# A change to a kernel

A Trainium2 kernel in raw Bass. Each change is traced through the code before it is run; then its result is given, and at the end why.

## The inputs

From the reference program:

~~~python
kernel_name = 'mk_cond_seq_d2_seqx_r4_29a394'
~~~

The reference program's inputs, by name, type and shape:

~~~text
x: float32 [16, 256, 256]
cond_2048: float32 [16, 512]
mask_BxSx1_fk1: float32 [16, 256, 1]
mask_BxS_ik0: int32 [16, 256]
L0_cond_ln_w: float32 [256]
L0_cond_ln_b: float32 [256]
L0_cond_Wq: float32 [256, 256]
L0_cond_bq: float32 [256]
L0_cond_Wk: float32 [256, 256]
L0_cond_bk: float32 [256]
L0_cond_Wv: float32 [256, 256]
L0_cond_bv: float32 [256]
L0_cond_W_emb: float32 [512, 512]
L0_cond_b_emb: float32 [512]
L0_cond_ln2_w: float32 [256]
L0_cond_ln2_b: float32 [256]
L0_cond_W_out: float32 [256, 256]
L0_cond_b_out: float32 [256]
L1_cond_norm_scale: float32 [256]
L1_cond_norm_bias: float32 [256]
L1_cond_Wq: float32 [256, 256]
L1_cond_bq: float32 [256]
L1_cond_Wk: float32 [256, 256]
L1_cond_bk: float32 [256]
L1_cond_Wv: float32 [256, 256]
L1_cond_bv: float32 [256]
L1_cond_film_emb_W: float32 [512, 512]
L1_cond_film_emb_b: float32 [512]
L1_cond_film_norm_scale: float32 [256]
L1_cond_film_norm_bias: float32 [256]
L1_cond_film_out_W: float32 [256, 256]
L1_cond_film_out_b: float32 [256]
~~~

## The kernel

This version passes the check below. Parts that the changes do not touch are left out, as marked.

~~~python
from contextlib import ExitStack
import concourse.bass as bass
from concourse import mybir
P = 128
ACT = mybir.ActivationFunctionType
ALU = mybir.AluOpType
F32 = mybir.dt.float32
F16 = mybir.dt.float16
I32 = mybir.dt.int32
AX_X = mybir.AxisListType.X
EPS = 1e-5
Z_SCALE = 256.0
W_SCALE = 64.0
G_SCALE = 64.0
QKV_SCALE = Z_SCALE * W_SCALE
OUT_SCALE = G_SCALE * W_SCALE * 2.0
MASK0 = 1.0e6
MASK1 = 1.0e30
BIG = 3.0e38
class Step:
    def __init__(self, base, front, layer=None):
        self.base, self.front, self.layer = base, front, layer
        self.static = layer is None
# ... lines 24 to 26 left out
        self.index = step.base + k
        self.parity = k % 2
        self.static = step.static
        self.exists = not step.static or 0 <= k < sequences * layers
        self.layer = k // sequences if step.static else step.layer
        self.sequence = self.index - self.layer * sequences
# ... lines 33 to 36 left out
def two_layers(nc, x, cond_t, mask0_row, mask1_row, mask0_col, mask1_col, identity, indicators,
               columns, rows, w_in, w_emb, w_out, out):
    B, S, D = x.shape
    L = w_in.shape[0]
    TE = w_emb.shape[1]
    T, C, EC = S // P, D // P, TE // P
    DH = (32, 16)
    HEADS = [D // d for d in DH]
    HC = [P // d for d in DH]
    N = T * D
    LAST = B * L
    assert T == 2 and C == 2 and L == 2 and B % 2 == 0
    x_dram = x.rearrange("b (t p) f -> p b t f", p=P)
    out_dram = out.rearrange("b (t p) f -> p b t f", p=P)
    mask_dram = nc.dram_tensor("mask_rows", (L, B, S), F32, kind="Internal").ap()
    ctx = ExitStack()
    with ctx:
        def sb(name, shape, dt=F32):
            return ctx.enter_context(nc.sbuf_tensor(name, shape, dt))
        def pair(name, shape, dt=F32):
            return [sb(f"{name}{i}", shape, dt) for i in range(2)]
        def bank(name):
            return ctx.enter_context(nc.psum_tensor(name, [P, 512], F32))
        def sem(name):
            return ctx.enter_context(nc.semaphore(name))
        x_all = sb("x_all", [P, B * N])
# ... lines 63 to 65 left out
        col = sb("col", [P, L * 18])
        w_raw = [sb(f"w_raw{l}", [P, C * 3 * D]) for l in range(L)]
        wo_raw = [sb(f"wo_raw{l}", [P, C * D]) for l in range(L)]
        bo = 2 * D
        wemb = [sb(f"wemb{l}", [P, EC * 2 * D]) for l in range(L)]
        row_b = [sb(f"row_b{l}", [P, 3 * D]) for l in range(L)]
        w_hi = [sb(f"w_hi{l}", [P, C * 3 * D], F16) for l in range(L)]
        w_lo = [sb(f"w_lo{l}", [P, C * 3 * D], F16) for l in range(L)]
        lnw = [sb(f"lnw{l}", [P, C]) for l in range(L)]
        wo_hi = [sb(f"wo_hi{l}", [P, C * D], F16) for l in range(L)]
        wo_lo = [sb(f"wo_lo{l}", [P, C * D], F16) for l in range(L)]
        ln_b = [sb(f"ln_b{l}", [P, C * P]) for l in range(L)]
        ck = [sb(f"ck{l}", [P, C]) for l in range(L)]
        bias_hi_lo = [sb(f"bias_hi_lo{l}", [P, 2 * D], F16) for l in range(L)]
        bias_row, bias_tmp = sb("bias_row", [64, 2 * D]), sb("bias_tmp", [64, 2 * D])
        sel_q = sb("sel_q", [P, P], F16)
        cond = sb("cond", [P, EC * B])
        cond_s = sb("cond_s", [P, EC * B])
        cond_t2 = sb("cond_t2", [P, EC * B])
        film = sb("film", [P, 4 * B])
# ... lines 86 to 88 left out
        m0r = sb("m0r", [B, S])
        m1r = sb("m1r", [B, S], I32)
        m_add = [sb(f"m_add{l}", [B, S]) for l in range(L)]
        neg_half = sb("neg_half", [P, T])
        x_stats, x_mv, x_rstd = pair("x_stats", [P, T * 6]), pair("x_mv", [P, T * 2]), pair("x_rstd", [P, T])
        x_ve, y_ve, x_nm, x_shift = (pair(n, [P, T]) for n in ("x_ve", "y_ve", "x_nm", "x_shift"))
        z, z_hi, z_lo = pair("z", [P, N]), pair("z_hi", [P, N], F16), pair("z_lo", [P, N], F16)
        m_row, k_add = pair("m_row", [P, S]), pair("k_add", [P, C * S])
# ... lines 97 to 114 left out
        ps_att = bank("ps_att")
        ps_y = [bank(f"ps_y{t}") for t in range(T)]
        const_in, cond_in, col_in, mask_in = map(sem, ("const_in", "cond_in", "col_in", "mask_in"))
        w_in_s = [sem(f"w_in{l}") for l in range(L)]
        w_late_in = [sem(f"w_late_in{l}") for l in range(L)]
        x_in = [sem(f"x_in{i}") for i in range(2)]
        m_row_in = [sem(f"m_row_in{i}") for i in range(2)]
        mask_rows_made, mask_rows_out = sem("mask_rows_made"), sem("mask_rows_out")
        ln_b_ready, lnw_ready, w_hi_made, w_ready = map(sem, ("ln_b_ready", "lnw_ready", "w_hi_made", "w_ready"))
        wo_hi_made, wo_ready = map(sem, ("wo_hi_made", "wo_ready"))
        rows_done, rows_made, rows_scaled, rows_split = map(sem, ("rows_done", "rows_made", "rows_scaled", "rows_split"))
        rows_ready, ck_done, ck_made, ck_ready = map(sem, ("rows_ready", "ck_done", "ck_made", "ck_ready"))
        film_done, film_made, film_mixed, item_col_ready = map(
            sem, ("film_done", "film_made", "film_mixed", "item_col_ready"))
        cond_tanh, cond_silu, vmask_made = map(sem, ("cond_tanh", "cond_silu", "vmask_made"))
        neg_half_made, sel_cleared, sel_made, ind_made, block_mask_made = map(
            sem, ("neg_half_made", "sel_cleared", "sel_made", "ind_made", "block_mask_made"))
        x_bn, x_stats_ready, x_powered, x_shift_ready, z_ready = map(
            sem, ("x_bn", "x_stats_ready", "x_powered", "x_shift_ready", "z_ready"))
# ... lines 134 to 138 left out
        k_rsum_ready, att_done, att_s_ready, att_t_done, att_t_ready = map(
            sem, ("k_rsum_ready", "att_done", "att_s_ready", "att_t_done", "att_t_ready"))
# ... lines 141 to 146 left out
        x_plus_ready, o_done, x_new, out_out = map(sem, ("x_plus_ready", "o_done", "x_new", "out_out"))
# ... lines 148 to 155 left out
        def steps(engine, run):
            for front in range(0, 6):
                run(Step(0, front))
            with engine.Fori(6, B - 1, 2) as r:
                for u in range(2):
                    run(Step(r, u, 0))
            for front in range(B, B + 6):
                run(Step(0, front))
            with engine.Fori(B + 6, LAST - 1, 2) as r:
                for u in range(2):
                    run(Step(r, u, 1))
            for front in range(LAST, LAST + 4):
                run(Step(0, front))
        def at(step, back):
            return Item(step, back, B, L)
        def part(tile, i, width=D):
            return tile[:, i * width:(i + 1) * width]
        @block.sync
        def _(sp):
            sp.dma_start(col[:, :], columns).then_inc(col_in, 16)
            sp.dma_start(w_raw[0][:, :].rearrange("p (c n) -> p c n", c=C),
                         w_in[0].rearrange("(c p) n -> p c n", p=P)).then_inc(w_in_s[0], 16)
            sp.dma_start(m0r[:, :], mask0_row).then_inc(mask_in, 16)
            sp.dma_start(m1r[:, :], mask1_row).then_inc(mask_in, 16)
            sp.dma_start(row_b[0][:, :], rows[0].partition_broadcast(P)).then_inc(w_in_s[0], 16)
            sp.wait_ge(mask_rows_made, L)
            for l in range(L):
                sp.dma_start(mask_dram[l], m_add[l][:, :]).then_inc(mask_rows_out, 16)
            sp.wait_ge(mask_rows_out, 16 * L)
            def step(s):
                m, done = at(s, 0), at(s, 4)
                if m.exists:
                    j, p = m.index, m.parity
                    if not m.first_two:
                        sp.wait_ge(k_add_ready, j - 1)
                    row = mask_dram[m.layer, m.sequence] if m.static else mask_dram[m.layer, bass.ds(m.sequence, 1), :].rearrange("a n -> (a n)")
                    sp.dma_start(m_row[p][:, :], row.partition_broadcast(P)).then_inc(m_row_in[p], 16)
                if s.static and s.front == 2:
                    with sp.Fori(2, B - 1, 2) as b:
                        for u in range(2):
                            sp.wait_ge(x_in[u], 8 * b)
                            sp.dma_start(x_all[:, bass.ds((b + u) * N, N)].rearrange("p (a t f) -> p a t f", a=1, t=T),
                                         x_dram[:, bass.ds(b + u, 1)]).then_inc(x_in[u], 16)
                if done.exists and done.layer == 1:
                    sp.wait_ge(x_new, done.index + 1)
                    sp.dma_start(out_dram[:, bass.ds(done.sequence, 1)],
                                 x_all[:, bass.ds(done.sequence * N, N)].rearrange("p (a t f) -> p a t f", a=1, t=T))\
                      .then_inc(out_out, 16)
            steps(sp, step)
            sp.wait_ge(out_out, 16 * B)
        @block.scalar
        def _(act):
# ... lines 208 to 211 left out
            act.dma_start(cond[:, :], cond_t).then_inc(cond_in, 16)
            act.dma_start(m0c[:, :], mask0_col).then_inc(cond_in, 16)
            act.dma_start(m1c[:, :], mask1_col).then_inc(cond_in, 16)
            for l in range(L):
                if l:
                    act.dma_start(w_raw[l][:, :].rearrange("p (c n) -> p c n", c=C),
                                  w_in[l].rearrange("(c p) n -> p c n", p=P)).then_inc(w_in_s[l], 16)
                    act.dma_start(row_b[l][:, :], rows[l].partition_broadcast(P)).then_inc(w_in_s[l], 16)
                act.dma_start(wo_raw[l][:, :].rearrange("p (c n) -> p c n", c=C),
                              w_out[l].rearrange("(c p) n -> p c n", p=P)).then_inc(w_late_in[l], 16)
                act.dma_start(wemb[l][:, :].rearrange("p (c n) -> p c n", c=EC),
                              w_emb[l].rearrange("(c p) n -> p c n", p=P)).then_inc(w_late_in[l], 16)
            def cond_half_tanh():
                act.wait_ge(cond_in, 48)
                nc.scalar.activation(cond_t2[:, :], cond[:, :], ACT.Tanh, scale=0.5).then_inc(cond_tanh, 1)
            def weights_high(l):
                W = 3 * D
                act.wait_ge(lnw_ready, l + 1)
                act.wait_ge(w_in_s[l], 32)
                for c in range(C):
                    last = nc.scalar.activation(part(w_hi[l], c, W), part(w_raw[l], c, W), ACT.Copy,
                                                scale=lnw[l][:, c:c + 1])
                last.then_inc(w_hi_made, 1)
            def out_weights_high(l):
                act.wait_ge(w_late_in[l], 32)
                nc.scalar.activation(wo_hi[l][:, :], wo_raw[l][:, :], ACT.Copy, scale=W_SCALE).then_inc(wo_hi_made, 1)
# ... lines 238 to 243 left out
            def exps_turned(a):
                j, p = a.index, a.parity
                act.wait_ge(eqt_done, j + 1)
                if not a.first_two:
                    act.wait_ge(y_done, j - 1)
                nc.scalar.activation(eq_t[p][:, :], ps_qy[:, :], ACT.Copy).then_inc(eq_t_ready, 1)
                act.wait_ge(ekr_done, j + 1)
                nc.scalar.activation(ek_row[p][:, :], ps_eo[:, :], ACT.Copy).then_inc(ek_row_ready, 1)
# ... lines 252 to 261 left out
            def exp_q(a):
                j, p = a.index, a.parity
                act.wait_ge(q_sub_ready, T * j + T)
                if not a.first_two:
                    act.wait_ge(eqt_done, j - 1)
                nc.scalar.activation(eq[p][:, :], q_sub[p][:, :], ACT.Exp, scale=1.0 / QKV_SCALE).then_inc(eq_ready, 1)
# ... lines 268 to 300 left out
            def v_masked(a, t):
                j, p = a.index, a.parity
                act.wait_ge(q_sub_ready, T * j + t + 1)
                if t == 0:
                    act.wait_ge(vcol_ready, j + 1)
                    if not a.first_two:
                        act.wait_ge(att_done, j - 1)
                nc.scalar.activation(part(v[p], t), ps_qv[t][:, D:2 * D], ACT.Copy, scale=vcol[p][:, t:t + 1])\
                  .then_inc(v_ready, 1)
            weights_high(0)
            def step(s):
                f, tz, pr, aa, o = (at(s, back) for back in range(5))
                if s.static and s.front == 2:
                    cond_half_tanh()
                    out_weights_high(0)
                if s.static and s.front == 4:
                    weights_high(1)
                if s.static and s.front == 5:
                    out_weights_high(1)
                if aa.exists:
                    exps_turned(aa)
                if tz.exists:
                    z_high(tz)
                if o.exists:
                    condition(o)
                if aa.exists and aa.layer == 1:
                    att_turned(aa)
                if o.exists:
                    g_high(o)
                if pr.exists:
                    v_masked(pr, 0)
                    exp_k(pr)
                if f.exists:
                    normalise(f)
                if pr.exists:
                    exp_q(pr)
                    v_masked(pr, 1)
            steps(act, step)
        @block.gpsimd
        def _(pool):
            pool.wait_ge(neg_half_made, 1)
            def indicators_in_place():
                pool.wait_ge(const_in, 32)
                first = 0
                for l in range(L):
                    for p in range(2):
                        for c in range(C):
                            base = c * (P + HC[l]) + P
                            last = pool.tensor_copy(att_e[l][p][:, base:base + HC[l]], head_ind[:, first:first + HC[l]])
                    first += HC[l]
                last.then_inc(ind_made, 1)
# ... lines 352 to 374 left out
            def v_columns(a):
                j, p = a.index, a.parity
                if a.starts_layer and a.layer == 0:
                    pool.wait_ge(vmask_made, 1)
                if not a.first_two:
                    pool.wait_ge(v_ready, T * (j - 1))
                first = a.sequence * 6 + 2 * C
                pool.tensor_copy(vcol[p][:, :], item_col[a.layer][:, bass.ds(first, T)]).then_inc(vcol_ready, 1)
# ... lines 383 to 400 left out
            def add_out_bias(a):
                j, p = a.index, a.parity
                if a.starts_layer:
                    pool.wait_ge(w_in_s[a.layer], 32)
                if a.layer == 0:
                    pool.wait_ge(x_in[p], 8 * (j - p) + 16)
                else:
                    pool.wait_ge(x_new, j - B + 1)
                if not a.first_two:
                    pool.wait_ge(x_new, j - 1)
                pool.tensor_tensor(x_plus[p][:, :].rearrange("p (t f) -> p t f", t=T),
# ... lines 412 to 414 left out
            def step(s):
                f, tz, o = at(s, 0), at(s, 1), at(s, 4)
                if o.exists:
                    y_normalise(o)
                    ab_columns(o)
                if f.exists:
                    x_scale(f)
                if o.exists:
                    add_out_bias(o)
                if f.exists:
                    k_addend(f)
                if tz.exists:
                    v_columns(tz)
                if s.static and s.front == 1:
                    indicators_in_place()
            steps(pool, step)
        @block.vector
        def _(dve):
            vec = nc.vector
            def constants():
                vec.memset(neg_half[:, :], -0.5).then_inc(neg_half_made, 1)
                for l in range(L):
                    vec.memset(bias_hi_lo[l][:, :], 0.0)
                vec.memset(sel_q[:, :], 0.0).then_inc(sel_cleared, 1)
                dve.wait_ge(sel_cleared, 1)
                for r in (0, 32):
                    last = vec.memset(sel_q[r:r + 1, :], Z_SCALE)
                last.then_inc(sel_made, 1)
            def mask_rows():
                dve.wait_ge(mask_in, 32)
                vec.tensor_scalar(m_add[0][:, :], m0r[:, :], -1.0, MASK0 * QKV_SCALE, ALU.add, ALU.mult)\
                   .then_inc(mask_rows_made, 1)
                vec.tensor_scalar(m_add[1][:, :], m1r[:, :], 1.0, -MASK1, ALU.is_equal, ALU.mult)\
                   .then_inc(mask_rows_made, 1)
            def block_masks():
                dve.wait_ge(const_in, 32)
                first = 0
                for l in range(L):
                    last = vec.tensor_copy(block_mask[l][:, :].rearrange("p (h d) -> p h d", d=DH[l]),
                                           head_ind[:, first:first + HC[l]].unsqueeze(2).to_broadcast([P, HC[l], DH[l]]))
                    first += HC[l]
                last.then_inc(block_mask_made, 1)
            def value_masks():
                dve.wait_ge(cond_in, 48)
                for t in range(T):
                    it = [item_col[l][:, :].rearrange("p (b k) -> p k b", k=6)[:, 2 * C + t, :] for l in range(L)]
                    vec.tensor_scalar(it[0], m0c[:, t * B:(t + 1) * B], 1.0 / QKV_SCALE, None, ALU.mult)
                    last = vec.tensor_scalar(it[1], m1c[:, t * B:(t + 1) * B], 1.0, 1.0 / QKV_SCALE,
                                             ALU.not_equal, ALU.mult)
                last.then_inc(vmask_made, 1)
            def ln_bias(l):
                dve.wait_ge(col_in, 16)
                for c in range(C):
                    b = col[:, 18 * l + 2 + c:18 * l + 3 + c]
                    last = vec.tensor_copy(ln_b[l][:, c * P:(c + 1) * P], b.to_broadcast([P, P]))
                last.then_inc(ln_b_ready, 1)
            def weight_scale(l):
                vec.tensor_scalar(lnw[l][:, :], col[:, 18 * l:18 * l + C], W_SCALE, None, ALU.mult).then_inc(lnw_ready, 1)
            def layer_weights(l):
                W = 3 * D
                dve.wait_ge(w_hi_made, l + 1)
                for c in range(C):
                    last = vec.scalar_tensor_tensor(part(w_lo[l], c, W), part(w_raw[l], c, W), lnw[l][:, c:c + 1],
                                                    part(w_hi[l], c, W), ALU.mult, ALU.subtract)
                last.then_inc(w_ready, 1)
            def out_weights(l):
                dve.wait_ge(wo_hi_made, l + 1)
                vec.scalar_tensor_tensor(wo_lo[l][:, :], wo_raw[l][:, :], W_SCALE, wo_hi[l][:, :],
                                         ALU.mult, ALU.subtract).then_inc(wo_ready, 1)
            def k_bias(l, bank):
                dve.wait_ge(ck_done, l + 1)
                vec.tensor_tensor(ck[l][:, :], bank[:, 0:C], col[:, 18 * l + 4:18 * l + 6], ALU.add).then_inc(ck_made, 1)
                dve.wait_ge(ck_made, l + 1)
                vec.tensor_scalar(ck[l][:, :], ck[l][:, :], QKV_SCALE, None, ALU.mult).then_inc(ck_ready, 1)
            def row_biases(l, bank):
                dve.wait_ge(rows_done, l + 1)
                if l:
                    dve.wait_ge(rows_ready, l)
                vec.tensor_tensor(bias_row[:, 0:2 * D], bank[0:64, :], row_b[l][0:64, 0:2 * D], ALU.add)\
                   .then_inc(rows_made, 1)
                dve.wait_ge(rows_made, l + 1)
                vec.tensor_scalar(bias_tmp[:, :], bias_row[:, :], W_SCALE, None, ALU.mult).then_inc(rows_scaled, 1)
                dve.wait_ge(rows_scaled, l + 1)
                vec.tensor_copy(bias_hi_lo[l][0:64, :], bias_tmp[:, :]).then_inc(rows_split, 1)
                dve.wait_ge(rows_split, l + 1)
                vec.tensor_tensor(bias_hi_lo[l][32:64, :], bias_tmp[32:64, :], bias_hi_lo[l][32:64, :],
                                  ALU.subtract).then_inc(rows_ready, 1)
            def silu_cond():
                dve.wait_ge(cond_tanh, 1)
                vec.scalar_tensor_tensor(cond_s[:, :], cond_t2[:, :], 1.0, cond[:, :], ALU.add, ALU.mult)\
                   .then_inc(cond_silu, 1)
            def film_columns(l, bank, first):
                base = 18 * l
                dve.wait_ge(film_done, l + 1)
                if l:
                    dve.wait_ge(item_col_ready, l)
                for e in range(2 * C):
                    last = vec.tensor_scalar(film[:, e * B:(e + 1) * B], bank[:, first + e * B:first + (e + 1) * B], 0.5,
                                             col[:, base + 6 + e:base + 7 + e], ALU.mult, ALU.add)
                last.then_inc(film_made, 1)
                dve.wait_ge(film_made, l + 1)
                it = item_col[l][:, :].rearrange("p (b k) -> p k b", k=6)
                for c in range(C):
                    l2w, l2b = col[:, base + 10 + c:base + 11 + c], col[:, base + 12 + c:base + 13 + c]
                    vec.tensor_scalar(it[:, 2 * c, :], film[:, c * B:(c + 1) * B], 1.0, l2w, ALU.add, ALU.mult)
                    last = vec.tensor_scalar(it[:, 2 * c + 1, :], film[:, c * B:(c + 1) * B], 1.0, l2b, ALU.add, ALU.mult)
                last.then_inc(film_mixed, 1)
                dve.wait_ge(film_mixed, l + 1)
                for c in range(C):
                    last = vec.tensor_tensor(it[:, 2 * c + 1, :], it[:, 2 * c + 1, :],
                                             film[:, (C + c) * B:(C + c + 1) * B], ALU.add)
                last.then_inc(item_col_ready, 1)
            def x_statistics(a):
                j, p = a.index, a.parity
                if a.layer == 0:
                    dve.wait_ge(x_in[p], 8 * (j - p) + 16)
                else:
                    dve.wait_ge(x_new, j - B + 1)
                for t in range(T):
                    last = vec.bn_stats(x_stats[p][:, 6 * t:6 * t + 6], x_all[:, bass.ds(a.sequence * N + t * D, D)])
                last.then_inc(x_bn, 1)
            def x_aggregate(a):
                j, p = a.index, a.parity
                free = [] if a.first_two else [(x_shift_ready, j - 1)]
                wait_apart(dve, a, (x_bn, j + 1), *free)
                for t in range(T):
                    last = vec.bn_aggr(x_mv[p][:, 2 * t:2 * t + 2], x_stats[p][:, 6 * t:6 * t + 6])
                last.then_inc(x_stats_ready, 1)
# ... lines 543 to 547 left out
            def k_shift(a):
                j, p = a.index, a.parity
                free = [] if a.first_two else [(ek_ready, j - 1)]
                wait_apart(dve, a, (k_done, j + 1), (k_add_ready, j + 1), *free)
                for c in range(C):
                    last = vec.tensor_tensor_reduce(out=part(k_neg[p], c), in0=part(ps_zk, c), in1=part(k_add[p], c),
                                                    scale=-1.0 / QKV_SCALE, scalar=BIG, op0=ALU.add, op1=ALU.min,
                                                    accum_out=k_neg_max[p][:, c:c + 1])
                last.then_inc(k_neg_ready, 1)
            def q_maximum(a, t):
                j, p, l = a.index, a.parity, a.layer
                dve.wait_ge(qv_done[t], j + 1)
                q = ps_qv[t][:, 0:D].rearrange("p (h d) -> p h d", d=DH[l])
                vec.tensor_reduce(q_max[p][:, t * 16:t * 16 + HEADS[l]], q, AX_X, ALU.max).then_inc(q_max_ready, 1)
            def q_shift(a, t):
                j, p, l = a.index, a.parity, a.layer
                dve.wait_ge(q_max_ready, T * j + t + 1)
                if t == 0 and not a.first_two:
                    dve.wait_ge(eq_ready, j - 1)
                q = ps_qv[t][:, 0:D].rearrange("p (h d) -> p h d", d=DH[l])
                q_m = q_max[p][:, t * 16:t * 16 + HEADS[l]]
                vec.tensor_tensor(part(q_sub[p], t).rearrange("p (h d) -> p h d", d=DH[l]), q,
                                  q_m.unsqueeze(2).to_broadcast([P, HEADS[l], DH[l]]), ALU.subtract)\
                   .then_inc(q_sub_ready, 1)
# ... lines 572 to 587 left out
            def y_views(a):
                W = P + HC[a.layer]
# ... lines 590 to 631 left out
            def residual(a):
                j = a.index
                dve.wait_ge(o_done, j + 1)
                dve.wait_ge(x_plus_ready, j + 1)
                vec.scalar_tensor_tensor(x_all[:, bass.ds(a.sequence * N, N)], ps_eo[:, :], 1.0 / OUT_SCALE,
                                         x_plus[a.parity][:, :], ALU.mult, ALU.add).then_inc(x_new, 1)
            constants()
            ln_bias(0)
            for l in range(L):
                weight_scale(l)
            mask_rows()
            layer_weights(0)
            def step(s):
                f, tz, pr, aa, o = (at(s, back) for back in range(5))
                if aa.exists:
                    k_sums(aa)
                if f.exists:
                    x_statistics(f)
                    x_aggregate(f)
                if s.static and s.front == 0:
                    k_bias(0, ps_y[0])
                    row_biases(0, ps_att)
                    block_masks()
                    value_masks()
                if pr.exists:
                    q_maximum(pr, 0)
                    q_shift(pr, 0)
                if tz.exists:
                    z_low(tz)
                if aa.exists:
                    att_scale(aa)
                if o.exists:
                    gate(o)
                if pr.exists:
                    q_maximum(pr, 1)
                if o.exists:
                    g_low(o)
                if aa.exists:
                    y_sums(aa)
                    y_divide(aa)
                    y_statistics(aa)
                    y_aggregate(aa)
                if pr.exists:
                    q_shift(pr, 1)
                if o.exists:
                    residual(o)
                if tz.exists:
                    k_shift(tz)
                if s.static and s.front == 2:
                    silu_cond()
                    out_weights(0)
                    film_columns(0, ps_y[0], 0)
                if s.static and s.front == 3:
                    ln_bias(1)
                    row_biases(1, ps_att)
                if s.static and s.front == 4:
                    k_bias(1, ps_att)
                    film_columns(1, ps_att, 64)
                    layer_weights(1)
                if s.static and s.front == 5:
                    out_weights(1)
            steps(dve, step)
        @block.tensor
        def _(pe):
            mm, turn = nc.tensor.matmul, nc.tensor.transpose
            W = 3 * D
            def row_bias_products(l, bank):
                pe.wait_ge(w_in_s[l], 32)
                pe.wait_ge(ln_b_ready, l + 1)
                if l:
                    pe.wait_ge(att_s_ready, 1)
                for c in range(C):
                    last = mm(bank[:, :], ln_b[l][:, c * P:(c + 1) * P], w_raw[l][:, c * W + D:(c + 1) * W],
                              start=(c == 0), stop=(c == C - 1))
                last.then_inc(rows_done, 1)
            def k_bias_products(l, bank):
                if l:
                    pe.wait_ge(rows_ready, l + 1)
                    pe.wait_ge(att_s_ready, 2)
                for d in range(C):
                    for c in range(C):
                        last = mm(bank[:, d:d + 1], w_raw[l][:, c * W + d * P:c * W + (d + 1) * P],
                                  ln_b[l][:, c * P:c * P + 1], start=(c == 0), stop=(c == C - 1))
                last.then_inc(ck_done, 1)
            def film_products(l, bank, first):
                pe.wait_ge(w_late_in[l], 32)
                pe.wait_ge(cond_silu, 1)
                pe.wait_ge(ck_made, l + 1)
                for e in range(2 * C):
                    for c in range(EC):
                        last = mm(bank[:, first + e * B:first + (e + 1) * B],
                                  wemb[l][:, c * 2 * D + e * P:c * 2 * D + (e + 1) * P],
                                  cond_s[:, c * B:(c + 1) * B], start=(c == 0), stop=(c == EC - 1))
                last.then_inc(film_done, 1)
            def turn_z(a):
                j, p = a.index, a.parity
                pe.wait_ge(z_ready, j + 1)
                if not (a.static and a.index == 0):
                    pe.wait_ge(k_neg_ready, j)
                for c in range(C):
                    for t in range(T):
                        last = turn(ps_zk[:, c * S + t * P:c * S + (t + 1) * P],
                                    z[p][:, t * D + c * P:t * D + (c + 1) * P], ident[:, :])
                last.then_inc(zt_done, 1)
# ... lines 736 to 784 left out
            def attend(a):
                j, p, l = a.index, a.parity, a.layer
                pe.wait_ge(ek_row_ready, j + 1)
                pe.wait_ge(v_ready, T * j + T)
                if a.static and a.index == 0:
                    pe.wait_ge(rows_ready, 1)
                elif a.static and a.index == 1:
                    pe.wait_ge(rows_ready, 2)
                elif a.static and a.index == 2:
                    pe.wait_ge(item_col_ready, 2)
                if not (a.static and a.index == 0):
                    if a.after_layer1:
                        pe.wait_ge(att_t_ready, j - B)
# ... lines 798 to 810 left out
            def attention_out(a):
                j, p, l = a.index, a.parity, a.layer
                E = P + HC[l]
# ... lines 814 to 850 left out
                                      start=(n == 0), stop=(n == 3 * C - 1))
                            n += 1
                last.then_inc(o_done, 1)
            row_bias_products(0, ps_att)
            k_bias_products(0, ps_y[0])
            pe.wait_ge(const_in, 32)
            def step(s):
                tz, pr, aa, o = (at(s, back) for back in range(1, 5))
                if pr.exists:
                    project_qv(pr, 0)
                if aa.exists:
                    turn_exps(aa)
                if tz.exists:
                    turn_z(tz)
                if o.exists:
                    turn_y(o)
                if aa.exists:
                    attend(aa)
                turns = aa.exists and aa.layer == 1
                if pr.exists:
                    project_qv(pr, 1, (lambda: turn_att(aa)) if turns else None)
                elif turns:
                    turn_att(aa)
                if aa.exists:
                    attention_out(aa)
                if tz.exists:
                    project_k(tz)
                if o.exists:
                    project_out(o)
                if s.static and s.front == 2:
                    film_products(0, ps_y[0], 0)
                if s.static and s.front == 3:
                    row_bias_products(1, ps_att)
                if s.static and s.front == 4:
                    k_bias_products(1, ps_att)
                    film_products(1, ps_att, 64)
            steps(pe, step)
def kernel(**inputs):
    import numpy as np
# ... lines 890 to 892 left out
    P, B, S = 128, f["x"].shape[0], f["x"].shape[1]
# ... lines 894 to 900 left out
    def column(a):
        return a.reshape(-1, P).T
# ... lines 903 to 922 left out
    aps = {n: nc.dram_tensor(f"in_{n}", a.shape, mybir.dt.from_np(a.dtype), kind="ExternalInput").ap()
           for n, a in arrays.items()}
    out = nc.dram_tensor("out_0", f["x"].shape, F32, kind="ExternalOutput").ap()
# ... lines 926 to 929 left out
~~~

## The check

Each version is built for the chip and then run in the instruction-level simulator with its race detector on. The run must end, and the outputs must be finite and agree with the reference within bounds. A version can fail by a data race, a semaphore race, a deadlock, NaN or inf, wrong values, a read of memory that it has not written, or a refusal by the build. The simulator fills memory that was never written with NaN and refuses most reads of bytes that still belong to an earlier tile. The race detector takes semaphore waits and drains, with what follows from them, as order. Queue order serves between TensorE's matmuls and transposes, except in the row-tile case below; on another engine it does not order a compute instruction's write after an earlier compute instruction's read, whatever the distance. It also counts as data races, when nothing orders them, two engines on one PSUM bank and 32-partition quadrant, reads included; two matmuls from different row tiles of one tiling mode into one bank and quadrant; and two Pool instructions in which different Q7 cores both read or both write the same 16 partitions, the cores being counted from each operand's start partition. A wait on an engine's compute instruction covers its earlier compute instructions. Most reads of SBUF or PSUM bytes last written under another tensor's name are refused, padding included.

## Change 1, to the kernel above

~~~diff
--- before.py
+++ after.py
@@ -77,7 +77,7 @@
         ln_b = [sb(f"ln_b{l}", [P, C * P]) for l in range(L)]
         ck = [sb(f"ck{l}", [P, C]) for l in range(L)]
         bias_hi_lo = [sb(f"bias_hi_lo{l}", [P, 2 * D], F16) for l in range(L)]
-        bias_row, bias_tmp = sb("bias_row", [64, 2 * D]), sb("bias_tmp", [64, 2 * D])
+        bias_row = sb("bias_row", [64, 2 * D])
         sel_q = sb("sel_q", [P, P], F16)
         cond = sb("cond", [P, EC * B])
         cond_s = sb("cond_s", [P, EC * B])
@@ -90,6 +90,7 @@
         m1r = sb("m1r", [B, S], I32)
         m_add = [sb(f"m_add{l}", [B, S]) for l in range(L)]
         neg_half = sb("neg_half", [P, T])
+        act_first = sb("act_first", [P, T])
         x_stats, x_mv, x_rstd = pair("x_stats", [P, T * 6]), pair("x_mv", [P, T * 2]), pair("x_rstd", [P, T])
         x_ve, y_ve, x_nm, x_shift = (pair(n, [P, T]) for n in ("x_ve", "y_ve", "x_nm", "x_shift"))
         z, z_hi, z_lo = pair("z", [P, N]), pair("z_hi", [P, N], F16), pair("z_lo", [P, N], F16)
@@ -116,13 +117,14 @@
         ps_y = [bank(f"ps_y{t}") for t in range(T)]
         const_in, cond_in, col_in, mask_in = map(sem, ("const_in", "cond_in", "col_in", "mask_in"))
         w_in_s = [sem(f"w_in{l}") for l in range(L)]
+        rows_in = [sem(f"rows_in{l}") for l in range(L)]
         w_late_in = [sem(f"w_late_in{l}") for l in range(L)]
-        x_in = [sem(f"x_in{i}") for i in range(2)]
+        x_in = [sem(f"x_in{i}") for i in range(4)]
         m_row_in = [sem(f"m_row_in{i}") for i in range(2)]
         mask_rows_made, mask_rows_out = sem("mask_rows_made"), sem("mask_rows_out")
         ln_b_ready, lnw_ready, w_hi_made, w_ready = map(sem, ("ln_b_ready", "lnw_ready", "w_hi_made", "w_ready"))
         wo_hi_made, wo_ready = map(sem, ("wo_hi_made", "wo_ready"))
-        rows_done, rows_made, rows_scaled, rows_split = map(sem, ("rows_done", "rows_made", "rows_scaled", "rows_split"))
+        rows_done, rows_made, rows_split = map(sem, ("rows_done", "rows_made", "rows_split"))
         rows_ready, ck_done, ck_made, ck_ready = map(sem, ("rows_ready", "ck_done", "ck_made", "ck_ready"))
         film_done, film_made, film_mixed, item_col_ready = map(
             sem, ("film_done", "film_made", "film_mixed", "item_col_ready"))
@@ -172,12 +174,18 @@
             return tile[:, i * width:(i + 1) * width]
         @block.sync
         def _(sp):
-            sp.dma_start(col[:, :], columns).then_inc(col_in, 16)
-            sp.dma_start(w_raw[0][:, :].rearrange("p (c n) -> p c n", c=C),
-                         w_in[0].rearrange("(c p) n -> p c n", p=P)).then_inc(w_in_s[0], 16)
-            sp.dma_start(m0r[:, :], mask0_row).then_inc(mask_in, 16)
-            sp.dma_start(m1r[:, :], mask1_row).then_inc(mask_in, 16)
-            sp.dma_start(row_b[0][:, :], rows[0].partition_broadcast(P)).then_inc(w_in_s[0], 16)
+            def load(tile, source, sem):
+                sp.dma_start(tile, source).then_inc(sem, 16)
+            def load_chunked(tile, source, chunks, sem):
+                load(tile[:, :].rearrange("p (c n) -> p c n", c=chunks), source.rearrange("(c p) n -> p c n", p=P), sem)
+            def load_sequences(first, n, sem):
+                load(x_all[:, first * N:(first + n) * N].rearrange("p (a t f) -> p a t f", a=n, t=T),
+                     x_dram[:, first:first + n], sem)
+            load(col[:, :], columns, col_in)
+            load(m0r[:, :], mask0_row, mask_in)
+            load(m1r[:, :], mask1_row, mask_in)
+            load_chunked(w_raw[0], w_in[0], C, w_in_s[0])
+            load(row_b[0][:, :], rows[0].partition_broadcast(P), rows_in[0])
             sp.wait_ge(mask_rows_made, L)
             for l in range(L):
                 sp.dma_start(mask_dram[l], m_add[l][:, :]).then_inc(mask_rows_out, 16)
@@ -188,14 +196,23 @@
                     j, p = m.index, m.parity
                     if not m.first_two:
                         sp.wait_ge(k_add_ready, j - 1)
-                    row = mask_dram[m.layer, m.sequence] if m.static else mask_dram[m.layer, bass.ds(m.sequence, 1), :].rearrange("a n -> (a n)")
+                    if m.static:
+                        row = mask_dram[m.layer, m.sequence]
+                    else:
+                        row = mask_dram[m.layer, bass.ds(m.sequence, 1), :].rearrange("a n -> (a n)")
                     sp.dma_start(m_row[p][:, :], row.partition_broadcast(P)).then_inc(m_row_in[p], 16)
+                if s.static and s.front == 0:
+                    load_chunked(wo_raw[0], w_out[0], C, w_late_in[0])
+                    load_chunked(wemb[0], w_emb[0], EC, w_late_in[0])
+                if s.static and s.front == 1:
+                    load_sequences(2, 4, x_in[2])
                 if s.static and s.front == 2:
-                    with sp.Fori(2, B - 1, 2) as b:
-                        for u in range(2):
-                            sp.wait_ge(x_in[u], 8 * b)
-                            sp.dma_start(x_all[:, bass.ds((b + u) * N, N)].rearrange("p (a t f) -> p a t f", a=1, t=T),
-                                         x_dram[:, bass.ds(b + u, 1)]).then_inc(x_in[u], 16)
+                    load_chunked(w_raw[1], w_in[1], C, w_in_s[1])
+                    load(row_b[1][:, :], rows[1].partition_broadcast(P), rows_in[1])
+                if s.static and s.front == 3:
+                    load_sequences(6, B - 6, x_in[3])
+                    load_chunked(wo_raw[1], w_out[1], C, w_late_in[1])
+                    load_chunked(wemb[1], w_emb[1], EC, w_late_in[1])
                 if done.exists and done.layer == 1:
                     sp.wait_ge(x_new, done.index + 1)
                     sp.dma_start(out_dram[:, bass.ds(done.sequence, 1)],
@@ -212,26 +229,18 @@
             act.dma_start(cond[:, :], cond_t).then_inc(cond_in, 16)
             act.dma_start(m0c[:, :], mask0_col).then_inc(cond_in, 16)
             act.dma_start(m1c[:, :], mask1_col).then_inc(cond_in, 16)
-            for l in range(L):
-                if l:
-                    act.dma_start(w_raw[l][:, :].rearrange("p (c n) -> p c n", c=C),
-                                  w_in[l].rearrange("(c p) n -> p c n", p=P)).then_inc(w_in_s[l], 16)
-                    act.dma_start(row_b[l][:, :], rows[l].partition_broadcast(P)).then_inc(w_in_s[l], 16)
-                act.dma_start(wo_raw[l][:, :].rearrange("p (c n) -> p c n", c=C),
-                              w_out[l].rearrange("(c p) n -> p c n", p=P)).then_inc(w_late_in[l], 16)
-                act.dma_start(wemb[l][:, :].rearrange("p (c n) -> p c n", c=EC),
-                              w_emb[l].rearrange("(c p) n -> p c n", p=P)).then_inc(w_late_in[l], 16)
+            act.wait_ge(neg_half_made, 1)
+            nc.scalar.activation(act_first[:, :], neg_half[:, :], ACT.Exp)
             def cond_half_tanh():
                 act.wait_ge(cond_in, 48)
                 nc.scalar.activation(cond_t2[:, :], cond[:, :], ACT.Tanh, scale=0.5).then_inc(cond_tanh, 1)
             def weights_high(l):
                 W = 3 * D
                 act.wait_ge(lnw_ready, l + 1)
-                act.wait_ge(w_in_s[l], 32)
-                for c in range(C):
-                    last = nc.scalar.activation(part(w_hi[l], c, W), part(w_raw[l], c, W), ACT.Copy,
-                                                scale=lnw[l][:, c:c + 1])
-                last.then_inc(w_hi_made, 1)
+                act.wait_ge(w_in_s[l], 16)
+                for c in range(C):
+                    nc.scalar.activation(part(w_hi[l], c, W), part(w_raw[l], c, W), ACT.Copy,
+                                         scale=lnw[l][:, c:c + 1]).then_inc(w_hi_made, 1)
             def out_weights_high(l):
                 act.wait_ge(w_late_in[l], 32)
                 nc.scalar.activation(wo_hi[l][:, :], wo_raw[l][:, :], ACT.Copy, scale=W_SCALE).then_inc(wo_hi_made, 1)
@@ -307,16 +316,8 @@
                         act.wait_ge(att_done, j - 1)
                 nc.scalar.activation(part(v[p], t), ps_qv[t][:, D:2 * D], ACT.Copy, scale=vcol[p][:, t:t + 1])\
                   .then_inc(v_ready, 1)
-            weights_high(0)
             def step(s):
                 f, tz, pr, aa, o = (at(s, back) for back in range(5))
-                if s.static and s.front == 2:
-                    cond_half_tanh()
-                    out_weights_high(0)
-                if s.static and s.front == 4:
-                    weights_high(1)
-                if s.static and s.front == 5:
-                    out_weights_high(1)
                 if aa.exists:
                     exps_turned(aa)
                 if tz.exists:
@@ -335,10 +336,27 @@
                 if pr.exists:
                     exp_q(pr)
                     v_masked(pr, 1)
+                if s.static and s.front == 0:
+                    weights_high(0)
+                    cond_half_tanh()
+                if s.static and s.front == 2:
+                    out_weights_high(0)
+                if s.static and s.front == 3:
+                    weights_high(1)
+                if s.static and s.front == B:
+                    out_weights_high(1)
             steps(act, step)
         @block.gpsimd
         def _(pool):
             pool.wait_ge(neg_half_made, 1)
+            def row_bias_pairs(l):
+                pool.wait_ge(sel_made, 1)
+                pool.wait_ge(rows_made, l + 1)
+                pool.tensor_scalar(bias_hi_lo[l][0:64, :], bias_row[:, :], W_SCALE, 1.0, ALU.mult, ALU.mult)\
+                    .then_inc(rows_split, 1)
+                pool.wait_ge(rows_split, l + 1)
+                pool.scalar_tensor_tensor(bias_hi_lo[l][32:64, :], bias_row[32:64, :], W_SCALE,
+                                          bias_hi_lo[l][32:64, :], ALU.mult, ALU.subtract).then_inc(rows_ready, 1)
             def indicators_in_place():
                 pool.wait_ge(const_in, 32)
                 first = 0
@@ -401,11 +419,8 @@
             def add_out_bias(a):
                 j, p = a.index, a.parity
                 if a.starts_layer:
-                    pool.wait_ge(w_in_s[a.layer], 32)
-                if a.layer == 0:
-                    pool.wait_ge(x_in[p], 8 * (j - p) + 16)
-                else:
-                    pool.wait_ge(x_new, j - B + 1)
+                    pool.wait_ge(rows_in[a.layer], 16)
+                pool.wait_ge(x_stats_ready, j + 1)
                 if not a.first_two:
                     pool.wait_ge(x_new, j - 1)
                 pool.tensor_tensor(x_plus[p][:, :].rearrange("p (t f) -> p t f", t=T),
@@ -426,16 +441,19 @@
                 if tz.exists:
                     v_columns(tz)
                 if s.static and s.front == 1:
+                    row_bias_pairs(0)
                     indicators_in_place()
+                if s.static and s.front == 3:
+                    row_bias_pairs(1)
             steps(pool, step)
         @block.vector
         def _(dve):
             vec = nc.vector
             def constants():
                 vec.memset(neg_half[:, :], -0.5).then_inc(neg_half_made, 1)
+                vec.memset(sel_q[:, :], 0.0).then_inc(sel_cleared, 1)
                 for l in range(L):
                     vec.memset(bias_hi_lo[l][:, :], 0.0)
-                vec.memset(sel_q[:, :], 0.0).then_inc(sel_cleared, 1)
                 dve.wait_ge(sel_cleared, 1)
                 for r in (0, 32):
                     last = vec.memset(sel_q[r:r + 1, :], Z_SCALE)
@@ -472,8 +490,8 @@
                 vec.tensor_scalar(lnw[l][:, :], col[:, 18 * l:18 * l + C], W_SCALE, None, ALU.mult).then_inc(lnw_ready, 1)
             def layer_weights(l):
                 W = 3 * D
-                dve.wait_ge(w_hi_made, l + 1)
-                for c in range(C):
+                for c in range(C):
+                    dve.wait_ge(w_hi_made, C * l + c + 1)
                     last = vec.scalar_tensor_tensor(part(w_lo[l], c, W), part(w_raw[l], c, W), lnw[l][:, c:c + 1],
                                                     part(w_hi[l], c, W), ALU.mult, ALU.subtract)
                 last.then_inc(w_ready, 1)
@@ -488,28 +506,22 @@
                 vec.tensor_scalar(ck[l][:, :], ck[l][:, :], QKV_SCALE, None, ALU.mult).then_inc(ck_ready, 1)
             def row_biases(l, bank):
                 dve.wait_ge(rows_done, l + 1)
+                dve.wait_ge(rows_in[l], 16)
                 if l:
                     dve.wait_ge(rows_ready, l)
-                vec.tensor_tensor(bias_row[:, 0:2 * D], bank[0:64, :], row_b[l][0:64, 0:2 * D], ALU.add)\
+                vec.tensor_tensor(bias_row[:, :], bank[0:64, :], row_b[l][0:64, 0:2 * D], ALU.add)\
                    .then_inc(rows_made, 1)
-                dve.wait_ge(rows_made, l + 1)
-                vec.tensor_scalar(bias_tmp[:, :], bias_row[:, :], W_SCALE, None, ALU.mult).then_inc(rows_scaled, 1)
-                dve.wait_ge(rows_scaled, l + 1)
-                vec.tensor_copy(bias_hi_lo[l][0:64, :], bias_tmp[:, :]).then_inc(rows_split, 1)
-                dve.wait_ge(rows_split, l + 1)
-                vec.tensor_tensor(bias_hi_lo[l][32:64, :], bias_tmp[32:64, :], bias_hi_lo[l][32:64, :],
-                                  ALU.subtract).then_inc(rows_ready, 1)
             def silu_cond():
                 dve.wait_ge(cond_tanh, 1)
                 vec.scalar_tensor_tensor(cond_s[:, :], cond_t2[:, :], 1.0, cond[:, :], ALU.add, ALU.mult)\
                    .then_inc(cond_silu, 1)
-            def film_columns(l, bank, first):
+            def film_columns(l, bank):
                 base = 18 * l
                 dve.wait_ge(film_done, l + 1)
                 if l:
                     dve.wait_ge(item_col_ready, l)
                 for e in range(2 * C):
-                    last = vec.tensor_scalar(film[:, e * B:(e + 1) * B], bank[:, first + e * B:first + (e + 1) * B], 0.5,
+                    last = vec.tensor_scalar(film[:, e * B:(e + 1) * B], bank[:, e * B:(e + 1) * B], 0.5,
                                              col[:, base + 6 + e:base + 7 + e], ALU.mult, ALU.add)
                 last.then_inc(film_made, 1)
                 dve.wait_ge(film_made, l + 1)
@@ -526,9 +538,9 @@
                 last.then_inc(item_col_ready, 1)
             def x_statistics(a):
                 j, p = a.index, a.parity
-                if a.layer == 0:
-                    dve.wait_ge(x_in[p], 8 * (j - p) + 16)
-                else:
+                if a.static and j in (0, 1, 2):
+                    dve.wait_ge(x_in[j], 16)
+                if a.layer == 1:
                     dve.wait_ge(x_new, j - B + 1)
                 for t in range(T):
                     last = vec.bn_stats(x_stats[p][:, 6 * t:6 * t + 6], x_all[:, bass.ds(a.sequence * N + t * D, D)])
@@ -636,11 +648,10 @@
                 vec.scalar_tensor_tensor(x_all[:, bass.ds(a.sequence * N, N)], ps_eo[:, :], 1.0 / OUT_SCALE,
                                          x_plus[a.parity][:, :], ALU.mult, ALU.add).then_inc(x_new, 1)
             constants()
-            ln_bias(0)
             for l in range(L):
+                ln_bias(l)
                 weight_scale(l)
             mask_rows()
-            layer_weights(0)
             def step(s):
                 f, tz, pr, aa, o = (at(s, back) for back in range(5))
                 if aa.exists:
@@ -649,10 +660,11 @@
                     x_statistics(f)
                     x_aggregate(f)
                 if s.static and s.front == 0:
-                    k_bias(0, ps_y[0])
-                    row_biases(0, ps_att)
                     block_masks()
                     value_masks()
+                    k_bias(0, ps_y[0])
+                if s.static and s.front == 1:
+                    layer_weights(0)
                 if pr.exists:
                     q_maximum(pr, 0)
                     q_shift(pr, 0)
@@ -677,18 +689,22 @@
                     residual(o)
                 if tz.exists:
                     k_shift(tz)
+                if s.static and s.front == 1:
+                    row_biases(0, ps_att)
+                    silu_cond()
                 if s.static and s.front == 2:
-                    silu_cond()
+                    film_columns(0, ps_y[0])
+                if s.static and s.front == 3:
                     out_weights(0)
-                    film_columns(0, ps_y[0], 0)
-                if s.static and s.front == 3:
-                    ln_bias(1)
                     row_biases(1, ps_att)
                 if s.static and s.front == 4:
                     k_bias(1, ps_att)
-                    film_columns(1, ps_att, 64)
                     layer_weights(1)
                 if s.static and s.front == 5:
+                    dve.wait_ge(x_in[3], 16)
+                if s.static and s.front == B:
+                    film_columns(1, ps_att)
+                if s.static and s.front == B + 1:
                     out_weights(1)
             steps(dve, step)
         @block.tensor
@@ -696,9 +712,8 @@
             mm, turn = nc.tensor.matmul, nc.tensor.transpose
             W = 3 * D
             def row_bias_products(l, bank):
-                pe.wait_ge(w_in_s[l], 32)
-                pe.wait_ge(ln_b_ready, l + 1)
                 if l:
+                    pe.wait_ge(w_in_s[l], 16)
                     pe.wait_ge(att_s_ready, 1)
                 for c in range(C):
                     last = mm(bank[:, :], ln_b[l][:, c * P:(c + 1) * P], w_raw[l][:, c * W + D:(c + 1) * W],
@@ -706,20 +721,25 @@
                 last.then_inc(rows_done, 1)
             def k_bias_products(l, bank):
                 if l:
-                    pe.wait_ge(rows_ready, l + 1)
                     pe.wait_ge(att_s_ready, 2)
+                else:
+                    pe.wait_ge(w_in_s[l], 16)
+                    pe.wait_ge(ln_b_ready, L)
                 for d in range(C):
                     for c in range(C):
                         last = mm(bank[:, d:d + 1], w_raw[l][:, c * W + d * P:c * W + (d + 1) * P],
                                   ln_b[l][:, c * P:c * P + 1], start=(c == 0), stop=(c == C - 1))
                 last.then_inc(ck_done, 1)
-            def film_products(l, bank, first):
+            def film_products(l, bank):
                 pe.wait_ge(w_late_in[l], 32)
                 pe.wait_ge(cond_silu, 1)
-                pe.wait_ge(ck_made, l + 1)
+                if l:
+                    pe.wait_ge(att_s_ready, B - 2)
+                else:
+                    pe.wait_ge(ck_made, 1)
                 for e in range(2 * C):
                     for c in range(EC):
-                        last = mm(bank[:, first + e * B:first + (e + 1) * B],
+                        last = mm(bank[:, e * B:(e + 1) * B],
                                   wemb[l][:, c * 2 * D + e * P:c * 2 * D + (e + 1) * P],
                                   cond_s[:, c * B:(c + 1) * B], start=(c == 0), stop=(c == EC - 1))
                 last.then_inc(film_done, 1)
@@ -786,12 +806,12 @@
                 j, p, l = a.index, a.parity, a.layer
                 pe.wait_ge(ek_row_ready, j + 1)
                 pe.wait_ge(v_ready, T * j + T)
-                if a.static and a.index == 0:
-                    pe.wait_ge(rows_ready, 1)
-                elif a.static and a.index == 1:
-                    pe.wait_ge(rows_ready, 2)
-                elif a.static and a.index == 2:
-                    pe.wait_ge(item_col_ready, 2)
+                if a.static and a.index in (0, 1):
+                    pe.wait_ge(rows_made, a.index + 1)
+                if a.static and a.index == 2:
+                    pe.wait_ge(ck_made, 2)
+                if a.static and a.index == B - 2:
+                    pe.wait_ge(film_made, 2)
                 if not (a.static and a.index == 0):
                     if a.after_layer1:
                         pe.wait_ge(att_t_ready, j - B)
@@ -851,7 +871,6 @@
                                       start=(n == 0), stop=(n == 3 * C - 1))
                             n += 1
                 last.then_inc(o_done, 1)
-            row_bias_products(0, ps_att)
             k_bias_products(0, ps_y[0])
             pe.wait_ge(const_in, 32)
             def step(s):
@@ -862,6 +881,8 @@
                     turn_exps(aa)
                 if tz.exists:
                     turn_z(tz)
+                if s.static and s.front == 1:
+                    row_bias_products(0, ps_att)
                 if o.exists:
                     turn_y(o)
                 if aa.exists:
@@ -878,12 +899,13 @@
                 if o.exists:
                     project_out(o)
                 if s.static and s.front == 2:
-                    film_products(0, ps_y[0], 0)
+                    film_products(0, ps_y[0])
                 if s.static and s.front == 3:
                     row_bias_products(1, ps_att)
                 if s.static and s.front == 4:
                     k_bias_products(1, ps_att)
-                    film_products(1, ps_att, 64)
+                if s.static and s.front == B:
+                    film_products(1, ps_att)
             steps(pe, step)
 def kernel(**inputs):
     import numpy as np
~~~

### Trace

1. Hunks in order.
- `bias_tmp` goes and `act_first` [P, T] comes. `rows_in` (2) is new, `x_in` grows to 4, `rows_scaled` goes.
- SP: masks are loaded before `w_raw[0]`. `row_b` moves to `rows_in`, late weights to fronts 0, 2 and 3, sequences 2..5 to `x_in[2]`, and 6..B-1 to `x_in[3]`.
- ACT: weight loads go and a first Exp comes. `w_hi_made` counts per chunk, and the one-off blocks move to fronts 0, 2, 3 and B.
- Pool: `row_bias_pairs` is new at fronts 1 and 3. `add_out_bias` waits on `rows_in` and `x_stats_ready`.
- DVE: the memset order changes, `layer_weights` waits per chunk, `row_biases` stops at `rows_made`, and film columns lose their offset. One-off blocks move, with a wait on `x_in[3]` at front 5.
- PE: row products move to step 1 and film products for layer 1 to front B. The guards in `attend` change.

2. Space and `act_first`. `bias_tmp` had 2*D floats per partition and `act_first` has 2, so use shrinks. The Exp reads `neg_half` after `neg_half_made` 1. Nobody reads its output.

3. Sequence loads. DVE waits `x_in[j]` 16 for j = 0, 1, 2. Do j = 3, 4, 5 lack a wait? They come in the same DMA as sequence 2, and DVE has already waited for all 16. Sequence 6 is read in the first loop trip, after front 5's `dve.wait_ge(x_in[3], 16)`. The loads of sequences 0 and 1 are in left-out lines.
Pool's `add_out_bias` now has `x_stats_ready >= j + 1`. The bn_aggr that increments it comes after DVE's own load wait, and for layer 1 after `x_new >= j - B + 1`. Pool's read is covered.

4. Startup cycle? DVE step 0 ends with `k_bias(0)`, fed by PE's first block, which waits only `w_in_s[0]` 16 and `ln_b_ready` 2. `ln_bias` runs for both layers before any step, giving 2. ACT step 0 runs `weights_high(0)` after `normalise`, so `w_hi_made` reaches 2. DVE step 1 waits 1 and then 2. PE step 1 runs `row_bias_products(0)` before `project_k`, and DVE runs `row_biases(0)` after `k_shift`. Pool's step 1 then gets `rows_made` 1. SP at front 3 needs `k_add_ready` 2, which Pool gives in step 1. The printed waits close no cycle.
For layer 1, `weights_high(1)` gives 3 and 4, and DVE waits C*1+0+1 = 3 and then 4.

5. Bank `ps_att`. Row products of layer 0 are read by DVE, which gives `rows_made` 1, and `attend(0)` waits for it at step 3. Row products of layer 1 follow `att_s_ready` 1, and `attend(1)` waits `rows_made` 2. `k_bias_products(1)` follows `att_s_ready` 2, and `attend(2)` waits `ck_made` 2.
At step B, aa is item B-3, so `att_s_ready` B-2 means its scaling is done. `attend(B-2)` in step B+1 is static and waits `film_made` 2. The bank is closed at each handover.

6. Bank `ps_y[0]`. Film products of layer 0 wait `ck_made` 1. The guard between DVE's read and `attention_out(0)` lies in a left-out part, and DVE's order there (film at front 2, attention scaling at step 3) is unchanged. Consumers of `item_col[1]` first come at step B+4, after `film_columns(1)` at step B. Their wait is left out too.

7. Bias pair data. `sel_made` comes on the last memset, behind both `bias_hi_lo` memsets, so Pool's wait covers them. `bias_row` is rewritten for layer 1 only after `rows_ready` 1. The values are rows 0..63 = fp16(64b), then rows 32..63 = 64b - hi, the same pair as before. All operands are in SBUF, so Pool may reach them.

8. Pool cores in the pair. The first instruction starts at partition 0 over 64 partitions: cores 0..3, with core 2 on 32..47 and core 3 on 48..63. The second has every operand starting at 32. Counted from that start, core 0 has 32..47 and core 1 has 48..63. Do the two collide? `pool.wait_ge(rows_split, l + 1)` stands between them, and it also covers Pool's earlier instructions. That side is ordered.

9. The other side of the same instruction. The next Pool work at front 1 is `indicators_in_place`: `pool.wait_ge(const_in, 32)` and then `tensor_copy(att_e..., head_ind...)` from partition 0. There core 2 reads and writes 32..47, while in the unfinished `scalar_tensor_tensor` core 0 reads and writes those same partitions. Does any wait order them? `const_in` comes from loads that do not depend on `rows_ready`. No Pool line waits `rows_ready`. The Trainium skill's GPSIMD page says that consecutive Pool instructions are no barrier between Q7 cores and that a core goes on when its own share is done.
The tensors differ, so this is no overlap of bytes. The check's rule, however, names the same 16 partitions and counts two reads as well, which a test on bytes would not call a race. By that wording the pair is a race.

10. Front 3. After `row_bias_pairs(1)`, Pool's next work is step 4's `y_normalise(0)`, whose lines are left out. DVE's `y_aggregate(0)` in step 3 precedes its `row_biases(1)`, so the y statistics do not imply `rows_ready` 2. A second instance is possible, but it is not needed.

11. Before the change, the printed Pool instructions all start at partition 0, so core and partition agree. The operand at partition 32 is the first to break that.

12. Weighing. Steps 3 to 7 show data, counts and banks ordered as far as printed. The fault found is the unordered neighbour at Pool front 1, which is in program order on every schedule. The forecast is a data race between the `scalar_tensor_tensor` starting at partition 32 and the first indicator copy. The doubt is whether the detector wants the same bytes and not only the same partitions. In that case the riskiest access, `bias_hi_lo[l][32:64]`, is closed by the `rows_split` wait.

Verdict before the run: it fails with a data race (chance of passing: 36 in 100).

### Result

The version was refused by the build.

~~~text
ValueError: I-939: Engine Pool is invalid for TensorScalarPtr instruction. Must be DVE. A scalar_tensor_tensor runs only on the Vector engine (DVE), and the compiler refuses the program. Use nc.vector.scalar_tensor_tensor
  line 448, in _: steps(pool, step)
  line 160, in steps: run(Step(0, front))
  line 444, in step: row_bias_pairs(0)
  line 358, in row_bias_pairs: pool.scalar_tensor_tensor(bias_hi_lo[l][32:64, :], bias_row[32:64, :], W_SCALE,
~~~

## Trying a fix

The build refuses `pool.scalar_tensor_tensor(bias_hi_lo[l][32:64, :], ...)`: by message I-939 Pool is invalid for this TensorScalarPtr instruction, which must run on DVE. The change added `row_bias_pairs`, called in step 0+1, and thereby moved the whole hi/lo split from DVE to Pool. The traceback stops at line 358, so the `pool.tensor_scalar` above it was accepted. A repair has to compute 64b - hi on DVE, after Pool has written hi. The end of `row_biases` suits: it runs once per layer, and DVE can wait there for `rows_split` l + 1, then increment `rows_ready`. Two Pool instructions would still start at partition 32, which steps 9 to 11 suspect; DVE has no such cores. No other printed Pool line uses this instruction.

~~~diff
--- before.py
+++ after.py
@@ -355,7 +355,4 @@
                 pool.tensor_scalar(bias_hi_lo[l][0:64, :], bias_row[:, :], W_SCALE, 1.0, ALU.mult, ALU.mult)\
                     .then_inc(rows_split, 1)
-                pool.wait_ge(rows_split, l + 1)
-                pool.scalar_tensor_tensor(bias_hi_lo[l][32:64, :], bias_row[32:64, :], W_SCALE,
-                                          bias_hi_lo[l][32:64, :], ALU.mult, ALU.subtract).then_inc(rows_ready, 1)
             def indicators_in_place():
                 pool.wait_ge(const_in, 32)
@@ -512,4 +509,7 @@
                 vec.tensor_tensor(bias_row[:, :], bank[0:64, :], row_b[l][0:64, 0:2 * D], ALU.add)\
                    .then_inc(rows_made, 1)
+                dve.wait_ge(rows_split, l + 1)
+                vec.scalar_tensor_tensor(bias_hi_lo[l][32:64, :], bias_row[32:64, :], W_SCALE,
+                                         bias_hi_lo[l][32:64, :], ALU.mult, ALU.subtract).then_inc(rows_ready, 1)
             def silu_cond():
                 dve.wait_ge(cond_tanh, 1)
~~~

The refused instruction now runs on DVE, with every operand starting at partition 32. `rows_split` orders it after Pool's write, and `rows_ready` still covers both reads of `bias_row` before layer 1 rewrites it. The new risk is a cycle: DVE now waits for Pool at fronts 1 and 3. Pool's printed work before those points needs only earlier DVE work. Left-out guards on moved blocks remain the larger doubt, since the refusal hid the whole run. Chance of passing: 80 in 100.

The patched version passed the check.

The run confirms that `scalar_tensor_tensor` is accepted on DVE and that its wait for Pool ends; it ran in the simulator, not on a chip. The patch cures the fault and gives up the second half of the split on Pool. "step 0+1" should read fronts 1 and 3. "Two Pool instructions would still start at partition 32" is false: only the subtraction has to. "A repair has to compute 64b - hi on DVE" is too strict: the build bars `scalar_tensor_tensor` from Pool, but the kernel issues `pool.tensor_scalar` and `pool.tensor_tensor`, so a scaling and a subtraction on Pool, with a scratch tile and waits before and after, were open too. "Pool's printed work before those points needs only earlier DVE work" is also false: before front 3 Pool waits for the loads behind `const_in` and, in `v_columns`, for ACT's `v_ready` from step 2. Those waits need no later DVE work in the printed lines, so they close no cycle there.

## Why change 1 failed

The deciding rule comes from the build: a `scalar_tensor_tensor` runs only on DVE, whatever the memory of its operands, their sizes and the semaphore values. Before the change, the split ran on DVE as `vec.tensor_copy` and `vec.tensor_tensor`. The refused program was not run.

On a chip. The build refuses this version, so no program exists and nothing reaches a chip.

The trace in hindsight. Step 7 stopped short at "All operands are in SBUF, so Pool may reach them." That holds for the memory, but the step did not test whether Pool accepts the operation. The printed code offered a hint, not the rule: every printed `scalar_tensor_tensor` of the passing kernel is a `vec` call, and the change adds the only printed one on `pool`. The rule itself had to be known.

Steps 9 and 12 forecast a race between that instruction and the first `indicators_in_place` copy. The build stops earlier, so this was not run. The missing wait is real in the failing text. The patched version needs none there, because the instruction that starts at partition 32 is now on DVE.

Step 6 is also false in saying that consumers of `item_col[1]` first come at step B+4. `v_columns` reads `item_col[a.layer]` for item B at step B+1. It reads only the columns from `2 * C` on, which `value_masks` writes and `vmask_made` covers, so nothing breaks there.

To carry over. When a change moves work to another engine, check each operation itself against what that engine accepts before tracing waits: operands that the engine can reach are not enough, and `scalar_tensor_tensor` runs only on DVE. Where the moved instruction starts at another partition than its Pool neighbours, check for a wait after it as well as before it.
